# A change to a kernel

A Trainium2 kernel in raw Bass. Each change is traced through the code before it is run; then its result is given, and at the end why.

## The inputs

The reference program's inputs, by name, type and shape:

~~~text
x: float32 [2, 256, 512]
ctx_4096: float32 [2, 512, 512]
L0_attn_Wq: float32 [512, 4096]
L0_attn_bq: float32 [4096]
L0_attn_Wk: float32 [512, 4096]
L0_attn_bk: float32 [4096]
L0_attn_Wv: float32 [512, 4096]
L0_attn_bv: float32 [4096]
L0_attn_Wo: float32 [4096, 512]
L0_attn_bo: float32 [512]
L0_attn_gq: float32 [4096]
L0_attn_gk: float32 [4096]
L0_xattn_x1_scale: float32 [1]
L0_xattn_x1_zp: float32 [1]
L0_xattn_x2_scale: float32 [1]
L0_xattn_x2_zp: float32 [1]
L0_ffn_base_W: float32 [512, 512]
L0_ffn_base_b: float32 [512]
L0_ffn_router_W: float32 [15, 512]
L0_ffn_router_b: float32 [15]
L0_ffn_A: float32 [8, 16, 512]
L0_ffn_B: float32 [8, 512, 16]
L0_ffn_expert_map: int32 [15]
~~~

## The kernel

This version passes the check below. Parts that the changes do not touch are left out, as marked.

~~~python
from contextlib import ExitStack
import concourse.bass as bass
from concourse import mybir
F32 = mybir.dt.float32
F32R = mybir.dt.float32r
BF16 = mybir.dt.bfloat16
I32 = mybir.dt.int32
ALU = mybir.AluOpType
ACT = mybir.ActivationFunctionType
AX = mybir.AxisListType
P = 128
B, S, D = 2, 256, 512
T = B * S
NT = T // P
NC = D // P
SKV = 512
NH, DH = 32, 128
NP = NH // 2
NS = 2 * NH
PW = 2 * DH
INNER = NH * DH
NE, RK, NR = 8, 16, 15
RA = P + NR + 1
# ... lines 24 to 30 left out
def decoder_layer(nc, x, ctx_t, wk, wq, wv, wo, bk, bq, bv, bo, gk, gq, qscal, ra_w, base_b, router_b, bm_w,
                  expert_map, out):
    st = ExitStack()
    with st:
        def sem(name):
            return st.enter_context(nc.semaphore(name))
        def bank(name, shape, dt=F32):
# ... lines 38 to 48 left out
        def here(name, shape, dt, at=None):
            return place(name, shape, dt, at)[0]
        xnt_hi = here("xnt_hi", [P, NC, T], F32R)
        xnt_lo = here("xnt_lo", [P, NC, T], F32R)
        k_all, k_at = place("k_all", [P, NH, T], F32)
        q_all, q_at = place("q_all", [P, NH, T], F32)
# ... lines 55 to 62 left out
        o_hi = here("o_hi", [P, T], F32R)
        o_lo = here("o_lo", [P, T], F32R)
        wo_hi = here("wo_hi", [P, D], F32R)
        wo_lo = here("wo_lo", [P, D], F32R)
        raw, raw_at = place("raw", [P, 4, 512], F32)
        probs = here("probs", [P, 2, 2, S], F32, raw_at + 2 * 2048)
        w_hi = here("w_hi", [P, 2, NC * PW], F32R)
        w_lo = here("w_lo", [P, 2, NC * PW], F32R)
# ... lines 71 to 76 stand in the diff
        g_c = here("g_c", [P, NH], F32)
# ... lines 78 to 91 left out
        qc = here("qc", [P, 8], F32)
        assert top[0] <= nc.sbuf_usable_end, (top[0], nc.sbuf_usable_end)
        half = NT * PW * 4
# ... lines 95 to 100 left out
        KS = T * 4
        ctx_f = here("ctx_f", [P, B * NC, SKV], F32, q_at)
# ... lines 103 to 108 stand in the diff
        em_i = here("em_i", [P, NR], I32, k_at + 12 * KS + 64)
        bb_b = here("bb_b", [P, D], F32, k_at + 14 * KS)
        wo_30_hi = here("wo_30_hi", [P, D], F32R, k_at + 5 * KS)
        wo_30_lo = here("wo_30_lo", [P, D], F32R, k_at + 6 * KS)
        k_31_hi = here("k_31_hi", [P, T], F32R, k_at + 7 * KS)
# ... lines 114 to 126 stand in the diff
        emf = here("emf", [P, NR], F32, small_at)
# ... lines 128 to 140 left out
        rsd = here("rsd", [P, NT], F32, small_at + 5632)
# ... lines 142 to 146 left out
        wo_last_hi = here("wo_last_hi", [P, D], F32R, q_at + 22 * KS)
        wo_last_lo = here("wo_last_lo", [P, D], F32R, q_at + 23 * KS)
        wo_last_f = here("wo_last_f", [P, D], F32, k_at + 4 * KS)
        o_last_hi = here("o_last_hi", [P, T], F32R, q_at + 24 * KS)
        o_last_lo = here("o_last_lo", [P, T], F32R, q_at + 25 * KS)
        hwt_hi = here("hwt_hi", [P, NT, P], F32R, qh_at)
        hwt_lo = here("hwt_lo", [P, NT, P], F32R, ql_at)
        acc = [bank(f"acc{t}", [P, D]) for t in range(NT)]
        p_v = bank("p_v", [P, 2, PW])
        p_s = bank("p_s", [P, 2, S])
        p_t = bank("p_t", [P, 2, S])
# ... lines 158 to 167 stand in the diff
        ln_shift = sem("ln_shift")
# ... lines 169 to 173 left out
        w_hi_done = sem("w_hi_done")
        w_lo_dve = sem("w_lo_dve")
        w_lo_pool = sem("w_lo_pool")
# ... lines 177 to 192 left out
        exp_done = sem("exp_done")
# ... lines 194 to 197 left out
        pt_lo_done = sem("pt_lo_done")
        pv_done = sem("pv_done")
        o_hi_done = sem("o_hi_done")
        o_lo_done = sem("o_lo_done")
        v_ready = sem("v_ready")
        v_hi_done = sem("v_hi_done")
        v_lo_done = sem("v_lo_done")
# ... lines 205 to 208 left out
        ctx_back = sem("ctx_back")
# ... lines 210 to 214 left out
        map_landed = sem("map_landed")
# ... lines 216 to 221 stand in the diff
        wo_last_done = sem("wo_last_done")
# ... lines 223 to 230 stand in the diff
        linear_done = sem("linear_done")
        q1_done = sem("q1_done")
        q1t_ready = sem("q1t_ready")
# ... lines 234 to 242 stand in the diff
        base_b_added = sem("base_b_added")
# ... lines 244 to 257 left out
        hwt_lo_done = sem("hwt_lo_done")
# ... lines 259 to 267 stand in the diff
        def head(a, h):
# ... lines 269 to 277 left out
        def _(sp):
# ... lines 279 to 284 left out
            def load_heads(w, i, before):
                for r in range(4):
                    sp.wait_ge(w_lo_dve, before + 4 * i + r - 3)
                    sp.dma_start(raw[:, r, :], w[bass.ds(4 * i + r, 1)].rearrange("a p n -> (a p) n")
                                 ).then_inc(w_landed[r], 16)
            sp.dma_start(qs_b[:], qscal.partition_broadcast(P)).then_inc(qs_landed, 16)
            for i in range(1, NH // 4):
                load_heads(wk, i, 0)
                if i <= NT:
                    g = slice(2 * (i - 1), 2 * i)
                    sp.dma_start(ctx_f[:, g, :], ctx_t[:, g, :]).then_inc(ctx_landed[i - 1], 16)
                if i == NT:
                    sp.dma_start(bo_b[:], bo.partition_broadcast(P)).then_inc(x_bo_landed, 16)
                    for t in range(NT):
# ... lines 299 to 305 stand in the diff
                             ).then_inc(w_landed[n], 16)
            def load_wo(h):
                sp.dma_start(raw[:, 1, :], wo[bass.ds(h, 1)].rearrange("a p n -> (a p) n")
                             ).then_inc(w_landed[1], 16)
            for n in range(4):
                sp.wait_ge(w_lo_dve, U1 - 3 + n if n < 2 else U1 + n - 1)
# ... lines 312 to 330 left out
            sp.dma_start(ra_f[:], ra_w).then_inc(ra_landed, 16)
            sp.dma_start(bm_f[:], bm_w).then_inc(bm_landed, 16)
            sp.dma_start(bb_b[:], base_b.partition_broadcast(P)).then_inc(base_b_landed, 16)
            sp.dma_start(rb_b[:], router_b.partition_broadcast(P)).then_inc(router_b_landed, 16)
            sp.dma_start(em_i[:], expert_map.partition_broadcast(P)).then_inc(map_landed, 16)
            pair_loads(11)
# ... lines 337 to 342 stand in the diff
            for n, (t, cols, y) in enumerate(out_parts()):
# ... lines 344 to 384 stand in the diff
            pe.wait_ge(x3_normed, t + 1)
            for c in range(NC):
                mm = pe.transpose(acc[t][:, c * P:(c + 1) * P], xn[:, t, c * P:(c + 1) * P], ident[:])
            mm.then_inc(x3t_ready, 1)
        def low_rank(pe, t):
# ... lines 390 to 393 left out
            for c in range(NC):
                pe.matmul(acc[t][:, 0:2 * RA], xnt_hi[:, c, tt], ra_hl[:, c, :, :].rearrange("p g n -> p (g n)"),
                          start=(c == 0), stop=False, skip_group_check=True)
                mm = pe.matmul(acc[t][:, 0:RA], xnt_lo[:, c, tt], ra_hl[:, c, 0, :], start=False,
                               stop=(c == NC - 1), skip_group_check=True)
            mm.then_inc(low_rank_ready, 1)
        def base_out(pe, t, chunks=range(NC), halves=(0, 1)):
            tt = slice(t * P, (t + 1) * P)
            if t == 0 and chunks[0] == 0:
                pe.wait_ge(w_lo_pool, NS - 1)
            if t < 2:
                pe.wait_ge(x2_done, 3 + t)
# ... lines 406 to 412 stand in the diff
                for c in chunks:
                    hi, lo = [w[:, g, c * PW:(c + 1) * PW] for w in (w_hi, w_lo)]
# ... lines 415 to 418 left out
        def _(pe):
# ... lines 420 to 448 left out
            def project(i, r, before):
# ... lines 450 to 455 left out
                for c in range(NC):
                    pe.matmul(p_flat[2 + n], hi[:, c, :], xnt_hi[:, c, :], start=(c == 0), stop=False)
                    pe.matmul(p_flat[2 + n], lo[:, c, :], xnt_hi[:, c, :], start=False, stop=False)
                    mm = pe.matmul(p_flat[2 + n], hi[:, c, :], xnt_lo[:, c, :], start=False, stop=(c == NC - 1))
                mm.then_inc(proj_ready, 1)
            def sum_squares(sums, dst, n):
                pe.wait_ge(summed, n)
                for t in range(NT):
                    mm = pe.matmul(dst[:, t:t + 1], sums[:, t * P:(t + 1) * P], ones[:, 0:1],
                                   start=True, stop=True)
                mm.then_inc(ssq_ready, 1)
            first_unit()
            for r in range(1, 4):
                project(0, r, 0)
# ... lines 470 to 477 stand in the diff
            pe.wait_ge(diag_made, NT)
            pe.matmul(p_flat[1], ones[:], diag[:].rearrange("p t n -> p (t n)"), start=True, stop=True
# ... lines 480 to 483 left out
            def scores(h, b, s=None):
# ... lines 485 to 501 left out
            def transpose_probs(s, b):
                pe.wait_ge(p_normed, s + 1)
                for m in range(2):
                    for a in range(2):
                        mm = pe.transpose(p_t[:, m, a * P:(a + 1) * P],
                                          probs[:, b, a, m * P:(m + 1) * P], ident[:])
                mm.then_inc(pt_ready, 1)
# ... lines 509 to 523 left out
            def project_out(h, b):
                if b == 0:
                    pe.wait_ge(o_lo_done, h + 1)
                    pe.wait_ge(w_lo_pool, 2 * h + 2)
                for t in (2 * b, 2 * b + 1):
                    tt = slice(t * P, (t + 1) * P)
                    pe.matmul(acc[t][:], o_hi[:, tt], wo_hi[:], start=False, stop=False, skip_group_check=True)
                    pe.matmul(acc[t][:], o_lo[:, tt], wo_hi[:], start=False, stop=False, skip_group_check=True)
                    mm = pe.matmul(acc[t][:], o_hi[:, tt], wo_lo[:], start=False, stop=False,
# ... lines 533 to 547 stand in the diff
                    mm = pe.matmul(acc[t][:], oh[:, tt], wl[:], start=False, stop=(w == 1), skip_group_check=True)
                    if w == 1:
                        mm.then_inc(x1_ready, 1)
            def probs_v(s, within, b, par, half):
                pe.wait_ge(pt_lo_done, s + 1)
# ... lines 553 to 559 stand in the diff
                mm.then_inc(pv_done, 1)
            def pair(p, par, first=False):
                for j in range(4):
# ... lines 563 to 571 left out
                    else:
                        v_tile(p + 1, j, 1 - par, w_lo_pool, 4 * p - 1)
                    if not (first and j < 2):
                        project_out(h - 1, b)
# ... lines 576 to 602 stand in the diff
            scores(0, 0)
            v_tile(0, 2, 0, w_lo_dve, U1 + 2)
# ... lines 605 to 610 left out
                pair(2 * i + 2, 0)
# ... lines 612 to 652 stand in the diff
                          ).then_inc(y_ready, 1)
        @block.scalar
        def _(act):
            def weights_hi(i, r, before, landed):
                u = before + 4 * i + r
                act.wait_ge(w_landed[r], 16 * (landed + i + 1))
                if not peeled(u, 0, 2):
                    act.wait_ge(proj_ready, u - 1)
                act.copy(w_hi[:, r % 2, 0:NC * DH], raw[:, r, :]).then_inc(w_hi_done, 1)
            def take(i, r, before, dst, bias):
# ... lines 663 to 671 left out
                else:
                    act.activation(head(dst, h), p_flat[2 + r % 2], ACT.Identity, bias=column(bias, h))
                    act.activation(square[:, r % 2, :], p_flat[2 + r % 2], ACT.Square, bias=column(bias, h)
# ... lines 675 to 680 stand in the diff
                               bias=x_bias[:, t:t + 1]).then_inc(ln_done_act, 1)
# ... lines 682 to 697 left out
            for r in range(4):
# ... lines 699 to 701 left out
                else:
                    if r == 2:
# ... lines 704 to 710 stand in the diff
            def pair_weights_hi(n, buf, half_, landed):
                act.wait_ge(w_landed[n], 16 * (NH // 2 + landed))
                act.copy(w_hi[:, buf, half_ * 512:(half_ + 1) * 512], raw[:, n, :]).then_inc(w_hi_done, 1)
            def split_k_hi(h):
                act.copy(k_hi[:], head(k_all, h)).then_inc(kq_hi, 1)
            def split_q_hi(h):
                act.copy(q_hi[:], head(q_all, h)).then_inc(kq_hi, 1)
            def v_half_hi(pair, e, par):
                act.wait_ge(v_ready, 2 * pair + e + 1)
                act.copy(v_hi[:, par, 2 * e:2 * e + 2, :], p_v[:]).then_inc(v_hi_done, 1)
            def exps(s, b, n):
                act.wait_ge(nb_done, s + 1)
                for a in range(2):
                    act.activation(probs[:, n, a, :], p_s[:, a, :], ACT.Exp, bias=nbias[:, n, a:a + 1],
                                   scale=rq_t[:, 2 * b + a:2 * b + a + 1], accum_out=rsum[:, n, a:a + 1]
                                   ).then_inc(exp_done, 1)
# ... lines 727 to 735 left out
            pair_weights_hi(0, 1, 0, 2)
            v_half_hi(0, 0, 0)
# ... lines 738 to 752 stand in the diff
                act.activation(o_hi[:], p_o[:], ACT.Identity, bias=column(bv_c, h - 1)).then_inc(o_hi_done, 1)
            def late_hi(n):
                if n == 0:
                    act.wait_ge(wo_last_landed, 16)
                    act.copy(wo_last_hi[:], wo_last_f[:]).then_inc(wo_last_hi_done, 1)
# ... lines 758 to 767 left out
            def probs_hi(s):
                act.wait_ge(pt_ready, s + 1)
                act.copy(pt_hi[:], p_t[:]).then_inc(pt_hi_done, 1)
            def pair(p, par):
                for j in range(4):
# ... lines 773 to 786 left out
                    if b == 1:
# ... lines 788 to 792 left out
                        act.copy(wo_hi[:], raw[:, 1, :]).then_inc(w_hi_done, 1)
                    else:
                        pair_weights_hi(0, par, j // 2, 3 + 2 * p + j // 2)
# ... lines 796 to 819 stand in the diff
                pair(2 * i + 1, 1)
# ... lines 821 to 824 left out
            def linear(t):
# ... lines 826 to 837 stand in the diff
                act.activation(xn[:, t, :], x_res[:, t, :], ACT.Identity, scale=rstd[:, t:t + 1],
                               bias=cb[:, t:t + 1]).then_inc(x3_normed, 1)
            def x3_hi(t):
# ... lines 841 to 861 stand in the diff
            normalise(3)
            x3_hi(2)
# ... lines 864 to 875 left out
        def _(pool):
# ... lines 877 to 910 left out
            def pair_chunk_lo(buf, half_, slot, n):
                cols = slice(half_ * 512, (half_ + 1) * 512)
                chunk_lo(w_lo[:, buf, cols], w_hi[:, buf, cols], slot, n)
# ... lines 914 to 927 left out
            def pair(p, par):
                for j in range(4):
# ... lines 930 to 935 left out
                    if peeled(p, NP - 5, NP - 4) and j == 0:
                        pool.memset(ones_b[:], 1.0).then_inc(ones_b_made, 1)
            def last_pair():
# ... lines 939 to 945 stand in the diff
                pair(2 * i + 2, 0)
# ... lines 947 to 957 stand in the diff
            pool.wait_ge(base_b_landed, 16)
            pool.wait_ge(x3_normed, NT)
            for t in range(NT):
                pool.tensor_tensor(x_res[:, t, :], x_res[:, t, :], bb_b[:], ALU.add).then_inc(base_b_added, 1)
        @block.vector
        def _(dve):
# ... lines 964 to 969 left out
            def later(ins):
                nonlocal links
                links += 1
                ins.then_inc(chain, 1)
                return links
            def done(n):
                dve.wait_ge(chain, n)
# ... lines 977 to 1011 left out
            def weights_lo(i, r, before):
                dve.wait_ge(w_hi_done, before + 4 * i + r + 1)
                n = r % 2
                dve.tensor_tensor(w_lo[:, n, 0:NC * DH], raw[:, r, :], w_hi[:, n, 0:NC * DH], ALU.subtract
                                  ).then_inc(w_lo_dve, 1)
# ... lines 1017 to 1043 left out
            def quantise_ctx(g, step):
                n = slice(2 * g, 2 * g + 2)
                c = ctx_f[:, n, :]
                if step == 0:
                    dve.wait_ge(ctx_landed[g], 16)
                    dve.tensor_scalar(c, c, qc[:, 1:2], qs_b[:, 3:4], ALU.mult, ALU.add).then_inc(ctx_step, 1)
                elif step == 1:
                    dve.wait_ge(ctx_step, 2 * g + 1)
                    dve.tensor_scalar(c, c, QMIN, QMAX, ALU.max, ALU.min).then_inc(ctx_step, 1)
                else:
# ... lines 1054 to 1059 stand in the diff
                dve.tensor_tensor(acc[t][:], xb[:, t, :], bo_b[:], ALU.add).then_inc(acc_seeded, 1)
            for i in range(1, NH // 4):
                for r in range(4):
                    weights_lo(i, r, 0)
                    n = 4 * (i - 1) + r - 3
                    if n < 0:
                        if r == 2:
# ... lines 1067 to 1079 stand in the diff
            dve.wait_ge(rms_done, 1)
            for t in range(NT):
                dve.tensor_scalar(diag[:, t, :], ident[:], rk_t[:, t:t + 1], None, ALU.mult).then_inc(diag_made, 1)
# ... lines 1083 to 1092 left out
            def slot_max(s, b, n):
                dve.wait_ge(scores_ready, s + 1)
                dve.tensor_reduce(nmax[:, n, :], p_s[:], AX.X, ALU.max, negate=True).then_inc(max_done, 1)
                dve.wait_ge(max_done, s + 1)
                dve.tensor_tensor(nbias[:, n, :], nmax[:, n, :], rq_t[:, 2 * b:2 * b + 2], ALU.mult
                                  ).then_inc(nb_done, 1)
            def slot_norm(s, n):
                dve.wait_ge(exp_done, 2 * s + 2)
                dve.reciprocal(rinv[:, n, :], rsum[:, n, :]).then_inc(rinv_done, 1)
                dve.wait_ge(rinv_done, s + 1)
                dve.tensor_scalar(probs[:, n, 0, :], probs[:, n, 0, :], rinv[:, n, 0:1], None, ALU.mult)
                dve.tensor_scalar(probs[:, n, 1, :], probs[:, n, 1, :], rinv[:, n, 1:2], None, ALU.mult
                                  ).then_inc(p_normed, 1)
            def v_half_lo(pair, e, par):
                dve.wait_ge(v_hi_done, 2 * pair + e + 1)
                dve.tensor_tensor(v_lo[:, par, 2 * e:2 * e + 2, :], p_v[:], v_hi[:, par, 2 * e:2 * e + 2, :],
                                  ALU.subtract).then_inc(v_lo_done, 1)
            def out_lo(h):
                dve.wait_ge(o_hi_done, h + 1)
                dve.scalar_tensor_tensor(out=o_lo[:], in0=p_o[:], scalar=column(bv_c, h), in1=o_hi[:],
                                         op0=ALU.add, op1=ALU.subtract).then_inc(o_lo_done, 1)
# ... lines 1114 to 1130 left out
            v_half_lo(0, 1, 0)
            def last_out_lo(n):
# ... lines 1133 to 1140 stand in the diff
                    dve.wait_ge(wo_last_hi_done, 1)
                    dve.tensor_tensor(wo_last_lo[:], wo_last_f[:], wo_last_hi[:], ALU.subtract
# ... lines 1143 to 1156 left out
            def probs_lo(s):
                dve.wait_ge(pt_hi_done, s + 1)
                dve.tensor_tensor(pt_lo[:], p_t[:], pt_hi[:], ALU.subtract).then_inc(pt_lo_done, 1)
# ... lines 1160 to 1189 left out
            def pair_coefficients(g):
                a = slice(2 * g, 2 * g + 2)
                dve.wait_ge(rstd_ready, g + 1)
                link(dve.tensor_scalar(cs[:, a], rstd[:, a], qc[:, 0:1], None, ALU.mult))
                link(dve.tensor_tensor(cm[:, a], mv[:, a, 0], cs[:, a], ALU.mult))
                dve.tensor_scalar(cb[:, a], cm[:, a], -1.0, qs_b[:, 1:2], ALU.mult, ALU.add).then_inc(coef_ready, 1)
# ... lines 1196 to 1214 stand in the diff
                return later(dve.bn_stats(stats[:, t, :], x_res[:, t, :]))
            def variance3(t, n):
                done(n)
                link(dve.bn_aggr(mv[:, t, :], stats[:, t, :]))
                dve.tensor_scalar(vare[:, t:t + 1], mv[:, t, 1:2], EPS_LN, None, ALU.add).then_inc(var_ready, 1)
            def bias3(t):
                dve.wait_ge(rstd_ready, 3 + t)
                dve.scalar_tensor_tensor(out=cb[:, t:t + 1], in0=mv[:, t, 0:1], scalar=-1.0,
                                         in1=rstd[:, t:t + 1], op0=ALU.mult, op1=ALU.mult).then_inc(coef_ready, 1)
            def x3_lo(t):
                dve.wait_ge(x3_hi_done, t + 1)
# ... lines 1226 to 1276 stand in the diff
            row_part()
            x3_lo(2)
            x3_lo(3)
            dve.wait_ge(router_b_landed, 16)
            def logits(t):
                dve.wait_ge(low_rank_ready, t + 1)
# ... lines 1283 to 1373 left out
~~~

## The check

Each version is built for the chip and then run in the instruction-level simulator with its race detector on. The run must end, and the outputs must be finite and agree with the reference within bounds. A version can fail by a data race, a semaphore race, a deadlock, NaN or inf, wrong values, a read of memory that it has not written, or a refusal by the build. The simulator fills memory that was never written with NaN and refuses most reads of bytes that still belong to an earlier tile. The race detector takes semaphore waits and drains, with what follows from them, as order. Queue order serves between TensorE's matmuls and transposes, except in the row-tile case below; on another engine it does not order a compute instruction's write after an earlier compute instruction's read, whatever the distance. It also counts as data races, when nothing orders them, two engines on one PSUM bank and 32-partition quadrant, reads included; two matmuls from different row tiles of one tiling mode into one bank and quadrant; and two Pool instructions in which different Q7 cores both read or both write the same 16 partitions, the cores being counted from each operand's start partition. A wait on an engine's compute instruction covers its earlier compute instructions. Most reads of SBUF or PSUM bytes last written under another tensor's name are refused, padding included.

## Change 1, to the kernel above

~~~diff
--- before.py
+++ after.py
@@ -71,6 +71,7 @@
         ident = here("ident", [P, P], F32)
         ident_r = here("ident_r", [P, P], F32R)
         ones = here("ones", [P, P], F32)
+        ones_r = here("ones_r", [P, P], F32R)
         bk_c = here("bk_c", [P, NH], F32)
         bq_c = here("bq_c", [P, NH], F32)
         bv_c = here("bv_c", [P, NH], F32)
@@ -103,6 +104,10 @@
         ctx_k = here("ctx_k", [P, B * NC, SKV], BF16, q_at + 8 * KS)
         xb = here("xb", [P, NT, D], F32, q_at + 12 * KS)
         bo_b = here("bo_b", [P, D], F32, q_at + 20 * KS)
+        ctx_sum = here("ctx_sum", [P, B, SKV], F32R, q_at + 16 * KS)
+        ctx_part = here("ctx_part", [P, 2 * B, SKV], F32, q_at + 24 * KS)
+        corr_f = here("corr_f", [P, B, SKV], F32, q_at + 22 * KS)
+        corr_kept = nc.dram_tensor("corr_kept", (P, B, SKV), F32, kind="Internal").ap()
         ctx_kept = nc.dram_tensor("ctx_kept", (P, B * NC, SKV), BF16, kind="Internal").ap()
         x_res = here("x_res", [P, NT, D], F32, k_at)
         rb_b = here("rb_b", [P, NR], F32, k_at + 12 * KS)
@@ -114,13 +119,14 @@
         k_31_lo = here("k_31_lo", [P, T], F32R, k_at + 8 * KS)
         q_31_hi = here("q_31_hi", [P, T], F32R, k_at + 9 * KS)
         q_31_lo = here("q_31_lo", [P, T], F32R, k_at + 10 * KS)
+        o_30_hi = here("o_30_hi", [P, T], F32R, k_at + 11 * KS)
+        o_30_lo = here("o_30_lo", [P, T], F32R, k_at + 13 * KS)
         bm_f = here("bm_f", [P, D], F32, k_at + 15 * KS)
         ra_f = here("ra_f", [P, NC * RA], F32, k_at + 16 * KS)
         ctx_q = here("ctx_q", [P, B * NC, SKV], BF16, k_at + 18 * KS)
         xn = here("xn", [P, NT, D], F32, q_at)
         q1t = here("q1t", [P, NT, NC, P], BF16, q_at + 6 * KS)
-        corr_hi = here("corr_hi", [P, B, SKV], F32R, q_at + 8 * KS)
-        corr_lo = here("corr_lo", [P, B, SKV], F32R, q_at + 4 * KS)
+        corr = here("corr", [P, B, SKV], F32, q_at + 8 * KS)
         hw = here("hw", [P, NT, P], F32, q_at + 10 * KS)
         ones_b = here("ones_b", [P, P], BF16, q_at + 11 * KS)
         small_at = q_at + 12 * KS
@@ -158,10 +164,15 @@
         p_o = bank("p_o", [P, T])
         p_flat = [p_v[:].rearrange("p a b -> p (a b)"), p_s[:].rearrange("p a b -> p (a b)"),
                   p_t[:].rearrange("p a b -> p (a b)"), p_o[:]]
+        last_o_bank = [p_flat[3][:, 0:S], p_flat[0][:, 0:S]]
+        product_bank = [p_flat[3], p_flat[0], p_flat[3], p_flat[0]]
+        q1t_bank = [p_flat[1], p_flat[2], p_flat[1], p_flat[2]]
+        y_bank = [p_flat[3], p_flat[0], p_flat[1], p_flat[2]]
         x_landed = [sem(f"x_landed{t}") for t in range(NT)]
         const_landed = sem("const_landed")
         w_landed = [sem(f"w_landed{r}") for r in range(4)]
         consts_made = sem("consts_made")
+        ones_r_made = sem("ones_r_made")
         ln_rstd = sem("ln_rstd")
         ln_var = sem("ln_var")
         ln_done = sem("ln_done")
@@ -216,6 +227,12 @@
         wo_last_landed = sem("wo_last_landed")
         stored = sem("stored")
         ctx_step = sem("ctx_step")
+        sum_step = sem("sum_step")
+        ctx_summed = sem("ctx_summed")
+        col_sums_ready = sem("col_sums_ready")
+        corr_made = sem("corr_made")
+        corr_kept_out = sem("corr_kept_out")
+        corr_back = sem("corr_back")
         chain = sem("chain")
         acc_seeded = sem("acc_seeded")
         wo_last_hi_done = sem("wo_last_hi_done")
@@ -223,8 +240,6 @@
         x1_ready = sem("x1_ready")
         ones_b_made = sem("ones_b_made")
         ctx_quantised = sem("ctx_quantised")
-        col_sums_ready = sem("col_sums_ready")
-        col_part_done = sem("col_part_done")
         var_ready = sem("var_ready")
         rstd_ready = sem("rstd_ready")
         coef_ready = sem("coef_ready")
@@ -234,9 +249,6 @@
         q1t_out = sem("q1t_out")
         row_part_done = sem("row_part_done")
         product_ready = sem("product_ready")
-        col_lo_done = sem("col_lo_done")
-        col_part_added = sem("col_part_added")
-        x1_kept = sem("x1_kept")
         row_sums_ready = sem("row_sums_ready")
         x2_done = sem("x2_done")
         x3_normed = sem("x3_normed")
@@ -259,9 +271,9 @@
         y_ready = sem("y_ready")
         out_done = sem("out_done")
         def last_halves():
-            return [p_flat[NT - 1][:, 0:PW], acc[1][:, 0:PW]]
+            return [y_bank[NT - 1][:, 0:PW], acc[1][:, 0:PW]]
         def out_parts():
-            whole = [(t, slice(0, D), p_flat[t]) for t in range(NT - 1)]
+            whole = [(t, slice(0, D), y_bank[t]) for t in range(NT - 1)]
             return whole + [(NT - 1, slice(g * PW, (g + 1) * PW), half) for g, half in enumerate(last_halves())]
         def peeled(n, first, end):
             return isinstance(n, int) and first <= n < end
@@ -299,7 +311,11 @@
                         sp.dma_start(xb[:, t, :], x[t]).then_inc(x_bo_landed, 16)
             sp.wait_ge(ctx_quantised, B * NC // 2)
             sp.dma_start(ctx_kept, ctx_k[:]).then_inc(ctx_kept_out, 16)
-            with sp.Fori(0, NH // 4) as i:
+            load_heads(wq, 0, NH)
+            load_heads(wq, 1, NH)
+            sp.wait_ge(corr_made, B)
+            sp.dma_start(corr_kept, corr_f[:]).then_inc(corr_kept_out, 16)
+            with sp.Fori(2, NH // 4) as i:
                 load_heads(wq, i, NH)
             def load_wv(pair, c, n):
                 sp.dma_start(raw[:, n, :], wv[bass.ds(2 * pair + c, 1)].rearrange("a p n -> (a p) n")
@@ -337,6 +353,8 @@
             sp.wait_ge(scores_ready, 2 * 22)
             sp.wait_ge(ctx_kept_out, 16)
             sp.dma_start(ctx_q[:], ctx_kept).then_inc(ctx_back, 16)
+            sp.wait_ge(corr_kept_out, 16)
+            sp.dma_start(corr[:], corr_kept).then_inc(corr_back, 16)
             for p in range(12, NP - 1):
                 pair_loads(p)
             pair_loads(NP - 1)
@@ -344,41 +362,36 @@
                 sp.wait_ge(out_done, n + 1)
                 sp.dma_start(out[t][:, cols], xn[:, t, cols]).then_inc(stored, 16)
             sp.wait_ge(stored, 16 * (NT + 1))
-        def column_sums(pe, b):
-            if b == 0:
-                pe.wait_ge(ctx_back, 16)
-                pe.wait_ge(ones_b_made, 1)
+        def transpose_q1(pe, t):
+            if t == 0:
+                pe.wait_ge(exp_done, 2 * NS)
+            elif t == 1:
+                pe.wait_ge(pt_lo_done, NS)
+            else:
+                pe.wait_ge(q1t_out, t - 1)
+            pe.wait_ge(q1_done, t + 1)
             for c in range(NC):
-                mm = pe.matmul(p_flat[b], ones_b[:], ctx_q[:, b * NC + c, :], start=(c == 0), stop=(c == NC - 1))
-            mm.then_inc(col_sums_ready, 1)
-        def add_column_part(pe, t):
-            if t % 2 == 0:
-                pe.wait_ge(col_lo_done, t // 2 + 1)
-            pe.wait_ge(linear_done, t + 1)
-            pe.matmul(acc[t][:], ident_r[:], corr_hi[:, t // 2, :], start=False, stop=False, skip_group_check=True)
-            pe.matmul(acc[t][:], ident_r[:], corr_lo[:, t // 2, :], start=False, stop=True, skip_group_check=True
-                      ).then_inc(col_part_added, 1)
-        def transpose_q1(pe, t):
-            pe.wait_ge(q1_done, t + 1)
-            if t >= 2:
-                pe.wait_ge(q1t_out, t - 1)
-            for c in range(NC):
-                mm = pe.transpose(p_flat[2 + t % 2][:, c * P:(c + 1) * P], xn[:, t, c * P:(c + 1) * P], ident[:])
+                mm = pe.transpose(q1t_bank[t][:, c * P:(c + 1) * P], xn[:, t, c * P:(c + 1) * P], ident[:])
             mm.then_inc(q1t_ready, 1)
         def quant_product(pe, t):
+            if t == 0:
+                pe.wait_ge(ctx_back, 16)
+                pe.wait_ge(o_lo_done, NH + 1)
+            elif t == 1:
+                pe.wait_ge(o_lo_done, NH + 2)
+            else:
+                pe.wait_ge(x2_done, t - 1)
             pe.wait_ge(q1t_out, t + 1)
-            if t >= 2:
-                pe.wait_ge(x2_done, t - 1)
-            elif t == 1:
-                pe.wait_ge(col_lo_done, 2)
             for c in range(NC):
-                mm = pe.matmul(p_flat[t % 2], q1t[:, t, c, :], ctx_q[:, t // 2 * NC + c, :], start=(c == 0),
+                mm = pe.matmul(product_bank[t], q1t[:, t, c, :], ctx_q[:, t // 2 * NC + c, :], start=(c == 0),
                                stop=(c == NC - 1))
             mm.then_inc(product_ready, 1)
         def row_sums(pe):
+            pe.wait_ge(q1t_out, NT)
+            pe.wait_ge(ones_b_made, 1)
             for t in range(NT):
                 for c in range(NC):
-                    mm = pe.matmul(p_flat[3][:, t:t + 1], q1t[:, t, c, :], ones_b[:, 0:1],
+                    mm = pe.matmul(q1t_bank[3][:, t:t + 1], q1t[:, t, c, :], ones_b[:, 0:1],
                                    start=(c == 0), stop=(c == NC - 1))
             mm.then_inc(row_sums_ready, 1)
         def transpose_x3(pe, t):
@@ -406,7 +419,7 @@
             elif t == 3:
                 pe.wait_ge(row_part_done, 1)
             if t < NT - 1:
-                groups = [(p_flat[t].rearrange("p (g n) -> p g n", g=2), slice(0, 2))]
+                groups = [(y_bank[t].rearrange("p (g n) -> p g n", g=2), slice(0, 2))]
             else:
                 groups = [(last_halves()[g], slice(g, g + 1)) for g in halves]
             for dst, g in groups:
@@ -470,8 +483,13 @@
             with pe.Fori(1, NH // 4) as i:
                 for r in range(4):
                     project(i, r, 0)
+            pe.wait_ge(ones_r_made, 1)
+            for b in range(B):
+                pe.wait_ge(ctx_summed, b + 1)
+                pe.matmul(p_flat[b], ones_r[:], ctx_sum[:, b, :], start=True, stop=True).then_inc(col_sums_ready, 1)
             project(0, 0, NH)
             project(0, 1, NH)
+            pe.wait_ge(corr_made, B)
             sum_squares(acc_k, p_flat[0], NH)
             project(0, 2, NH)
             project(0, 3, NH)
@@ -533,15 +551,16 @@
                                    skip_group_check=True)
                 if b == 1:
                     mm.then_inc(wo_used, 1)
-            def project_last(n):
+            def project_last(n, tiles=range(2)):
                 w, b = n % 2, n // 2
                 pe.wait_ge(o_lo_done, NH - 1 + n)
                 if w == 0:
                     pe.wait_ge(w_lo_pool, NS - 3)
                 else:
                     pe.wait_ge(wo_last_done, 1)
-                oh, ol, wh, wl = ((o_hi, o_lo, wo_30_hi, wo_30_lo), (o_last_hi, o_last_lo, wo_last_hi, wo_last_lo))[w]
-                for t in (2 * b, 2 * b + 1):
+                oh, ol, wh, wl = ((o_30_hi, o_30_lo, wo_30_hi, wo_30_lo),
+                                  (o_last_hi, o_last_lo, wo_last_hi, wo_last_lo))[w]
+                for t in [2 * b + i for i in tiles]:
                     tt = slice(t * P, (t + 1) * P)
                     pe.matmul(acc[t][:], oh[:, tt], wh[:], start=False, stop=False, skip_group_check=True)
                     pe.matmul(acc[t][:], ol[:, tt], wh[:], start=False, stop=False, skip_group_check=True)
@@ -553,7 +572,7 @@
                 for m in range(2):
                     cols = slice(within * DH, (within + 1) * DH)
                     vh, vl = v_hi[:, par, 2 * b + m, cols], v_lo[:, par, 2 * b + m, cols]
-                    dst = p_o[:, half * S:(half + 1) * S]
+                    dst = half if not isinstance(half, int) else p_o[:, half * S:(half + 1) * S]
                     pe.matmul(dst, vh, pt_hi[:, m, :], start=(m == 0), stop=False)
                     pe.matmul(dst, vl, pt_hi[:, m, :], start=False, stop=False)
                     mm = pe.matmul(dst, vh, pt_lo[:, m, :], start=False, stop=(m == 1))
@@ -576,27 +595,38 @@
                     if j == 0:
                         pe.wait_ge(v_lo_done, 2 * p + 2)
                     probs_v(s, j // 2, b, par, b)
+            def last_scores(s):
+                j = s - (NS - 4)
+                scores(NH - 2 + j % 2, j // 2, s)
+            def last_probs_v(s):
+                j = s - (NS - 4)
+                probs_v(s, j % 2, j // 2, 1, last_o_bank[j % 2])
             def last_pair():
-                for j in range(4):
-                    s = NS - 4 + j
-                    if j < 3:
-                        scores(NH - 2 + (j + 1) % 2, (j + 1) // 2, s + 1)
-                    transpose_probs(s, j % 2)
-                    if j == 0:
-                        v_tile(NP - 1, 3, 1, w_lo_pool, 0, range(NC - 1, NC))
-                    if j == 3:
-                        column_sums(pe, 0)
-                    if j < 2:
-                        project_out(NH - 3, j)
-                    if j > 0:
-                        project_last(j - 1)
-                    if j == 0:
-                        pe.wait_ge(v_lo_done, NH - 1)
-                    if j == 2:
-                        pe.wait_ge(v_lo_done, NH)
-                    probs_v(s, j % 2, j // 2, 1, j % 2)
-                column_sums(pe, 1)
-                project_last(3)
+                s = NS - 4
+                last_scores(s + 1)
+                transpose_probs(s, 0)
+                v_tile(NP - 1, 3, 1, w_lo_pool, 0, range(NC - 1, NC))
+                last_scores(s + 2)
+                pe.wait_ge(v_lo_done, NH - 1)
+                pe.wait_ge(o_lo_done, NH - 2)
+                last_probs_v(s)
+                transpose_probs(s + 1, 1)
+                project_out(NH - 3, 0)
+                pe.wait_ge(v_lo_done, NH)
+                last_probs_v(s + 1)
+                last_scores(s + 3)
+                transpose_probs(s + 2, 0)
+                project_last(0)
+                project_last(1)
+                last_probs_v(s + 2)
+                transpose_probs(s + 3, 1)
+                project_out(NH - 3, 1)
+                pe.wait_ge(o_lo_done, NH)
+                last_probs_v(s + 3)
+                project_last(2)
+                project_last(3, range(0, 1))
+                transpose_q1(pe, 0)
+                project_last(3, range(1, 2))
             v_tile(0, 0, 0, w_lo_dve, U1 + 2)
             v_tile(0, 1, 0, w_lo_dve, U1 + 2)
             sum_squares(acc_q, p_flat[2], U1)
@@ -612,41 +642,35 @@
             for p in range(NP - 5, NP - 1):
                 pair(p, p % 2)
             last_pair()
-            transpose_q1(pe, 0)
-            add_column_part(pe, 0)
-            add_column_part(pe, 1)
             quant_product(pe, 0)
             transpose_q1(pe, 1)
             quant_product(pe, 1)
-            add_column_part(pe, 2)
             transpose_q1(pe, 2)
-            add_column_part(pe, 3)
             transpose_q1(pe, 3)
+            transpose_x3(pe, 0)
             quant_product(pe, 2)
-            transpose_x3(pe, 0)
             quant_product(pe, 3)
             row_sums(pe)
+            low_rank(pe, 0)
             transpose_x3(pe, 1)
-            low_rank(pe, 0)
-            base_out(pe, 0, range(0, 2))
+            base_out(pe, 0)
             transpose_x3(pe, 2)
-            base_out(pe, 0, range(2, NC))
+            low_rank(pe, 1)
             transpose_x3(pe, 3)
-            low_rank(pe, 1)
+            base_out(pe, 1, range(0, 2))
             low_rank(pe, 2)
             low_rank(pe, 3)
-            base_out(pe, 1)
+            base_out(pe, 1, range(2, NC))
             base_out(pe, 2)
+            base_out(pe, 3, halves=(0,))
             pe.wait_ge(hw_done, 1)
             for t in range(NT):
                 mm = pe.transpose(acc[0][:, t * P:(t + 1) * P], hw[:, t, :], ident[:])
             mm.then_inc(hwt_ready, 1)
-            base_out(pe, 3, halves=(0,))
+            base_out(pe, 3, halves=(1,))
             pe.wait_ge(rab_lo_done, 2)
             pe.wait_ge(hwt_lo_done, 1)
             for n, (t, cols, y) in enumerate(out_parts()):
-                if n == NT:
-                    base_out(pe, 3, halves=(1,))
                 pe.matmul(y, hwt_hi[:, t, :], bm_hi[:, cols], start=False, stop=False, skip_group_check=True)
                 pe.matmul(y, hwt_lo[:, t, :], bm_hi[:, cols], start=False, stop=False, skip_group_check=True)
                 pe.matmul(y, hwt_hi[:, t, :], bm_lo[:, cols], start=False, stop=True, skip_group_check=True
@@ -675,6 +699,7 @@
                                    ).then_inc(squared, 1)
             act.wait_ge(consts_made, 1)
             act.copy(ident_r[:], ident[:])
+            act.copy(ones_r[:], ones[:]).then_inc(ones_r_made, 1)
             def normalise_x(t):
                 act.wait_ge(ln_shift, t // 2 + 1)
                 act.activation(xin[:, t, :], xin[:, t, :], ACT.Identity, scale=rstd[:, t:t + 1],
@@ -704,7 +729,12 @@
                         act.wait_ge(acc_seeded, NT)
                         act.wait_ge(ctx_kept_out, 16)
                     take(0, r - 2, NH, q_all, bq_c)
-            with act.Fori(1, NH // 4) as i:
+            with act.Fori(1, 3) as i:
+                for r in range(4):
+                    weights_hi(i, r, NH, NH // 4)
+                    take(i if r >= 2 else i - 1, (r - 2) % 4, NH, q_all, bq_c)
+            act.wait_ge(corr_kept_out, 16)
+            with act.Fori(3, NH // 4) as i:
                 for r in range(4):
                     weights_hi(i, r, NH, NH // 4)
                     take(i if r >= 2 else i - 1, (r - 2) % 4, NH, q_all, bq_c)
@@ -738,15 +768,11 @@
             pair_weights_hi(1, 1, 1, 2)
             exps(0, 0, 0)
             v_half_hi(0, 1, 0)
-            def column_part(b):
-                act.wait_ge(col_sums_ready, b + 1)
-                act.activation(corr_hi[:, b, :], p_flat[b], ACT.Copy, scale=qc[:, 3:4]
-                               ).then_inc(col_part_done, 1)
             def last_out_hi(n):
                 act.wait_ge(pv_done, NS - 3 + n)
                 cols = slice(n // 2 * S, (n // 2 + 1) * S)
                 h = NH - 2 + n % 2
-                act.activation((o_hi, o_last_hi)[n % 2][:, cols], p_o[:, n % 2 * S:(n % 2 + 1) * S], ACT.Identity,
+                act.activation((o_30_hi, o_last_hi)[n % 2][:, cols], last_o_bank[n % 2], ACT.Identity,
                                bias=bv_c[:, h:h + 1]).then_inc(o_hi_done, 1)
             def head_out_hi(h):
                 act.wait_ge(pv_done, 2 * h)
@@ -796,24 +822,24 @@
                     if b == 1 and peeled(s, 47, 56):
                         late_hi((s - 47) // 2)
             def last_pair():
-                p = NP - 1
-                for j in range(4):
-                    s = NS - 4 + j
-                    if j == 0:
-                        head_out_hi(NH - 2)
-                    else:
-                        last_out_hi(j - 1)
-                    probs_hi(s)
-                    if j < 3:
-                        exps(s + 1, (j + 1) // 2, (j + 1) % 2)
-                    if j == 0:
-                        act.wait_ge(w_landed[1], 16 * (NH // 2 + 3 + 2 * p))
-                        act.copy(wo_30_hi[:], raw[:, 1, :]).then_inc(w_hi_done, 1)
-                        v_half_hi(NP - 1, 1, 1)
-                        pair_weights_hi(0, 1, 0, 3 + 2 * p)
-                    elif j == 2:
-                        pair_weights_hi(0, 1, 1, 4 + 2 * p)
-                column_part(0)
+                s = NS - 4
+                landed = 3 + 2 * (NP - 1)
+                head_out_hi(NH - 2)
+                probs_hi(s)
+                exps(s + 1, 0, 1)
+                v_half_hi(NP - 1, 1, 1)
+                act.wait_ge(w_landed[1], 16 * (NH // 2 + landed))
+                act.copy(wo_30_hi[:], raw[:, 1, :]).then_inc(w_hi_done, 1)
+                probs_hi(s + 1)
+                exps(s + 2, 1, 0)
+                last_out_hi(0)
+                pair_weights_hi(0, 1, 0, landed)
+                last_out_hi(1)
+                probs_hi(s + 2)
+                exps(s + 3, 1, 1)
+                probs_hi(s + 3)
+                last_out_hi(2)
+                pair_weights_hi(0, 1, 1, landed + 1)
                 last_out_hi(3)
             pair(0, 0)
             with act.Fori(0, (NP - 6) // 2) as i:
@@ -826,12 +852,9 @@
                 act.wait_ge(coef_ready, t // 2 + 1)
                 act.activation(xn[:, t, :], acc[t][:], ACT.Relu, scale=cs[:, t:t + 1], bias=cb[:, t:t + 1]
                                ).then_inc(linear_done, 1)
-            def keep_x1(t):
-                act.wait_ge(col_part_added, t + 1)
-                act.copy(x_res[:, t, :], acc[t][:]).then_inc(x1_kept, 1)
             def q1_out(t):
                 act.wait_ge(q1t_ready, t + 1)
-                act.activation(q1t[:, t, :, :].rearrange("p c n -> p (c n)"), p_flat[2 + t % 2], ACT.Identity,
+                act.activation(q1t[:, t, :, :].rearrange("p c n -> p (c n)"), q1t_bank[t], ACT.Identity,
                                bias=qc[:, 7:8]).then_inc(q1t_out, 1)
             def normalise(t):
                 act.wait_ge(coef_ready, 3 + t)
@@ -841,21 +864,16 @@
                 act.wait_ge(x3t_ready, t + 1)
                 act.copy(xnt_hi[:, :, t * P:(t + 1) * P], acc[t][:].rearrange("p (c n) -> p c n", c=NC)
                          ).then_inc(x3_hi_done, 1)
-            column_part(1)
             linear(0)
             linear(1)
             q1_out(0)
-            keep_x1(0)
-            keep_x1(1)
             q1_out(1)
             linear(2)
             linear(3)
-            keep_x1(2)
+            normalise(0)
             q1_out(2)
-            normalise(0)
             q1_out(3)
             x3_hi(0)
-            keep_x1(3)
             normalise(1)
             x3_hi(1)
             normalise(2)
@@ -939,7 +957,6 @@
                 n = 4 + 4 * (NP - 1)
                 chunk_lo(wo_30_lo[:], wo_30_hi[:], 1, n)
                 pair_chunk_lo(1, 0, 0, n + 1)
-                pair_chunk_lo(1, 1, 0, n + 2)
             pair(0, 0)
             with pool.Fori(0, (NP - 6) // 2) as i:
                 pair(2 * i + 1, 1)
@@ -947,11 +964,14 @@
             for p in range(NP - 5, NP - 1):
                 pair(p, p % 2)
             last_pair()
-            for g in range(2):
+            def pair_rstd(g):
                 pool.wait_ge(var_ready, g + 1)
                 pool.tensor_tensor(rstd[:, 2 * g:2 * g + 2], vare[:, 2 * g:2 * g + 2], mhalf[:, 0:2], ALU.pow
                                    ).then_inc(rstd_ready, 1)
+            pair_rstd(0)
+            pair_chunk_lo(1, 1, 0, 4 + 4 * (NP - 1) + 2)
             mark_experts()
+            pair_rstd(1)
             for t in range(NT):
                 pool.wait_ge(var_ready, 3 + t)
                 pool.tensor_tensor(rstd[:, t:t + 1], vare[:, t:t + 1], mhalf[:, 0:1], ALU.pow).then_inc(rstd_ready, 1)
@@ -1054,6 +1074,19 @@
                     dve.wait_ge(ctx_step, 2 * g + 2)
                     dve.tensor_scalar(ctx_k[:, n, :], c, ROUND, ROUND + MID, ALU.add, ALU.subtract
                                       ).then_inc(ctx_quantised, 1)
+            def sum_ctx(b, step):
+                if step < 2:
+                    dve.wait_ge(ctx_quantised, 2 * b + step + 1)
+                    n = b * NC + 2 * step
+                    dve.tensor_tensor(ctx_part[:, 2 * b + step, :], ctx_k[:, n, :], ctx_k[:, n + 1, :], ALU.add
+                                      ).then_inc(sum_step, 1)
+                else:
+                    dve.wait_ge(sum_step, 2 * b + 2)
+                    dve.tensor_tensor(ctx_sum[:, b, :], ctx_part[:, 2 * b, :], ctx_part[:, 2 * b + 1, :], ALU.add
+                                      ).then_inc(ctx_summed, 1)
+            def make_corr(b):
+                dve.wait_ge(col_sums_ready, b + 1)
+                dve.tensor_scalar(corr_f[:, b, :], p_flat[b], qc[:, 3:4], None, ALU.mult).then_inc(corr_made, 1)
             def seed_acc(t):
                 if t == 0:
                     dve.wait_ge(x_bo_landed, 16 * (NT + 1))
@@ -1067,13 +1100,18 @@
                             quant_constants()
                     elif n < 12:
                         quantise_ctx(n // 3, n % 3)
-                    elif n < 24 and n % 3 == 0:
-                        seed_acc(n // 3 - 4)
+                    elif n < 18:
+                        sum_ctx((n - 12) // 3, n % 3)
+                    elif n < 22:
+                        seed_acc(n - 18)
             def mean_squares(src, n):
                 dve.wait_ge(ssq_ready, n)
                 dve.tensor_scalar(ssq[:], src[:, 0:NT], 1.0 / INNER, EPS_RMS, ALU.mult, ALU.add
                                   ).then_inc(ssq_out, 1)
-            for r in range(3):
+            weights_lo(0, 0, NH)
+            make_corr(0)
+            make_corr(1)
+            for r in range(1, 3):
                 weights_lo(0, r, NH)
             mean_squares(p_flat[0], 1)
             weights_lo(0, 3, NH)
@@ -1133,8 +1171,8 @@
                 dve.wait_ge(o_hi_done, NH - 1 + n)
                 cols = slice(n // 2 * S, (n // 2 + 1) * S)
                 h = NH - 2 + n % 2
-                dve.scalar_tensor_tensor(out=(o_lo, o_last_lo)[n % 2][:, cols], in0=p_o[:, n % 2 * S:(n % 2 + 1) * S],
-                                         scalar=bv_c[:, h:h + 1], in1=(o_hi, o_last_hi)[n % 2][:, cols],
+                dve.scalar_tensor_tensor(out=(o_30_lo, o_last_lo)[n % 2][:, cols], in0=last_o_bank[n % 2],
+                                         scalar=bv_c[:, h:h + 1], in1=(o_30_hi, o_last_hi)[n % 2][:, cols],
                                          op0=ALU.add, op1=ALU.subtract).then_inc(o_lo_done, 1)
             def late_lo(n):
                 if n == 0:
@@ -1196,19 +1234,19 @@
             def quantise(t):
                 dve.wait_ge(linear_done, t + 1)
                 dve.tensor_scalar(xn[:, t, :], xn[:, t, :], QMAX, ROUND, ALU.min, ALU.add).then_inc(q1_done, 1)
-            def second_sum(t):
-                dve.wait_ge(x1_kept, t + 1)
+            def add_correction(t):
+                if t == 0:
+                    dve.wait_ge(corr_back, 16)
+                dve.wait_ge(x1_ready, t + 1)
+                return later(dve.tensor_tensor(x_res[:, t, :], acc[t][:], corr[:, t // 2, :], ALU.add))
+            def second_sum(t, n):
+                done(n)
                 dve.wait_ge(product_ready, t + 1)
-                dve.scalar_tensor_tensor(out=x_res[:, t, :], in0=p_flat[t % 2], scalar=qc[:, 2:3],
+                dve.scalar_tensor_tensor(out=x_res[:, t, :], in0=product_bank[t], scalar=qc[:, 2:3],
                                          in1=x_res[:, t, :], op0=ALU.mult, op1=ALU.add).then_inc(x2_done, 1)
-            def column_lo(b):
-                dve.wait_ge(col_part_done, b + 1)
-                dve.scalar_tensor_tensor(out=corr_lo[:, b, :], in0=p_flat[b], scalar=qc[:, 3:4],
-                                         in1=corr_hi[:, b, :], op0=ALU.mult, op1=ALU.subtract
-                                         ).then_inc(col_lo_done, 1)
             def row_part():
                 dve.wait_ge(row_sums_ready, 1)
-                dve.tensor_scalar(rsd[:], p_flat[3][:, 0:NT], qc[:, 5:6], qc[:, 6:7], ALU.mult, ALU.add
+                dve.tensor_scalar(rsd[:], q1t_bank[3][:, 0:NT], qc[:, 5:6], qc[:, 6:7], ALU.mult, ALU.add
                                   ).then_inc(row_part_done, 1)
             def stats3(t):
                 dve.wait_ge(x2_done, t + 1)
@@ -1226,51 +1264,53 @@
                 tt = slice(t * P, (t + 1) * P)
                 dve.tensor_tensor(xnt_lo[:, :, tt], acc[t][:].rearrange("p (c n) -> p c n", c=NC),
                                   xnt_hi[:, :, tt], ALU.subtract).then_inc(x3_lo_done, 1)
+            slot_max(NS - 3, 0, 1)
             out_lo(NH - 3)
-            slot_max(NS - 3, 0, 1)
             probs_lo(NS - 4)
             slot_norm(NS - 3, 1)
-            last_out_lo(0)
+            v_half_lo(NP - 1, 1, 1)
             slot_max(NS - 2, 1, 0)
             probs_lo(NS - 3)
             slot_norm(NS - 2, 0)
-            v_half_lo(NP - 1, 1, 1)
+            last_out_lo(0)
+            slot_max(NS - 1, 1, 1)
             last_out_lo(1)
-            slot_max(NS - 1, 1, 1)
             probs_lo(NS - 2)
+            slot_norm(NS - 1, 1)
             stats1(0)
-            slot_norm(NS - 1, 1)
-            last_out_lo(2)
-            probs_lo(NS - 1)
             n = stats1(1)
             pair_variance(0, n)
-            column_lo(0)
+            probs_lo(NS - 1)
+            last_out_lo(2)
+            pair_coefficients(0)
+            c0 = add_correction(0)
             last_out_lo(3)
-            pair_coefficients(0)
-            column_lo(1)
             quantise(0)
+            c1 = add_correction(1)
+            quantise(1)
             stats1(2)
             n = stats1(3)
             pair_variance(1, n)
-            quantise(1)
-            second_sum(0)
+            second_sum(0, c0)
+            n0 = stats3(0)
             pair_coefficients(1)
-            n0 = stats3(0)
             variance3(0, n0)
+            second_sum(1, c1)
             quantise(2)
-            second_sum(1)
             bias3(0)
             quantise(3)
             n1 = stats3(1)
+            c2 = add_correction(2)
             variance3(1, n1)
-            second_sum(2)
+            c3 = add_correction(3)
+            x3_lo(0)
             bias3(1)
+            second_sum(2, c2)
+            second_sum(3, c3)
             n2 = stats3(2)
             variance3(2, n2)
-            x3_lo(0)
-            second_sum(3)
+            n3 = stats3(3)
             bias3(2)
-            n3 = stats3(3)
             variance3(3, n3)
             x3_lo(1)
             bias3(3)
~~~

### Trace

1. The hunks, in order.
- SBUF/DRAM: new `ones_r` (512 B), `ctx_sum` (q slots 16–17), `ctx_part` (24–27), `corr_f` (22–23), DRAM `corr_kept`. A slot is KS = 2048 B.
- `o_30_hi`/`o_30_lo` at k slots 11 and 13; `corr` (q slots 8–9) replaces `corr_hi`/`corr_lo`.
- Bank tables `last_o_bank`, `product_bank`, `q1t_bank`, `y_bank`.
- Seven semaphores added; five declarations removed, one of them only moved.
- SP: two wq trips peeled, `corr_f` stored, `corr` loaded back.
- PE: `column_sums` and `add_column_part` removed; new waits in `transpose_q1`, `quant_product`, `row_sums`; early column-sum matmuls into `p_flat[0..1]`; `last_pair` and tail reordered.
- ACT: `ones_r` copy, split loop, reordered `last_pair`, `column_part` and `keep_x1` removed.
- Pool: the last `pair_chunk_lo` moves after `pair_rstd(0)`.
- DVE: `sum_ctx`, `make_corr`, later `seed_acc`, new `add_correction`, reordered tail.

2. `sum_ctx`. n runs up to 4·6+3−3 = 24. n = 12..14 gives b = 0, 15..17 gives b = 1, 18..21 seeds acc 0..3. For b = 1, step 1: wait `ctx_quantised` 4, chunks 6 and 7, which `quantise_ctx(3)` wrote. The final add waits `sum_step` 2b+2. The inputs are quantised integers in BF16, so the sums of four are small integers. DVE writing F32R into SBUF and an all-F32R matmul of 512 columns into one bank are legal operands. The indices match.

3. Early PSUM use. PE writes `p_flat[b]` after `ctx_summed` b+1 and `ones_r_made`. `make_corr(b)` waits `col_sums_ready` b+1. Can `sum_squares(acc_k, p_flat[0], NH)` or the `diag` matmul into `p_flat[1]` overwrite the sums early? `pe.wait_ge(corr_made, B)` stands before both. The line that writes `ones` is left out.

4. Can q heads overwrite the new buffers? ACT writes heads 0–1 after `acc_seeded` 4, which covers every earlier DVE instruction, `sum_ctx` included. The first loop (i = 1, 2) writes heads 2–9, over `ctx_k` slots 8–9, already released by `acc_seeded` and `ctx_kept_out`. Heads 10 and up follow `act.wait_ge(corr_kept_out, 16)`, which follows `corr_made` 2 and so PE's read of `ctx_sum`. Slots 16–17 and 22–27 are protected by that wait.

5. A cycle there? The store is issued after `load_heads(wq, 1, NH)`, whose last wait is `w_lo_dve` 36. That needs `weights_lo(0, 3, NH)`, behind `mean_squares`, behind `corr_made`, behind the column sums that need only `ctx_summed`. ACT's `corr_kept_out` wait comes after i = 2, later than the store. Nothing loops back.

6. `corr` is written by DMA after `scores_ready` 44 and `corr_kept_out`; q heads 8–9 are consumed by then. Its first read waits `corr_back` 16.

7. Last pair, s = 60..63, bank by bank.
- `probs_v(60)` writes `p_o`; `o_lo_done` 30 (from `out_lo(29)`) frees it.
- `probs_v(61)` writes `p_v`; `v_lo_done` 32 frees it and implies `v_hi_done` 32.
- `probs_v(62)` writes `p_o` after `project_last(0)` waited `o_lo_done` 31.
- `probs_v(63)` writes `p_v` after `o_lo_done` 32.
- Each `transpose_probs(s+1)` follows the `pt_lo_done` s+1 wait in `probs_v(s)`.
- `o_hi_done` counts 30, then 31..34, matching `NH - 1 + n`.
- `o_hi` stays intact for the late `project_out(29, 1)` because head 30 now goes to `o_30_hi`, written by `last_out_hi(0)` and `(2)` before its reads.
- `project_out(29, 0)` precedes `project_last(1)`, and `project_out(29, 1)` precedes `project_last(3)`, so `x1_ready` marks full sums.
The waits inside `scores` are left out. With them releasing `p_s` on `exp_done`, the three queues run through without a cycle.

8. Pool. `pair_rstd(0)` needs `var_ready` 1, which DVE gives before `probs_lo(63)`. The moved `pair_chunk_lo` needs ACT's second `pair_weights_hi`, behind `pv_done` 63 only. `base_out` waits `w_lo_pool` 63 for it. This holds.

9. Waits lost with the removed blocks. In the old code the users of `acc[t]` formed a chain: `linear(t)`, then `linear_done`, `add_column_part`, `col_part_added`, `keep_x1` on ACT. The new reader is DVE:
`dve.wait_ge(corr_back, 16)`, `dve.wait_ge(x1_ready, t + 1)`, `dve.tensor_tensor(x_res[:, t, :], acc[t][:], corr[:, t // 2, :], ALU.add)`.
ACT still reads the same bank:
`act.wait_ge(coef_ready, t // 2 + 1)`, `act.activation(xn[:, t, :], acc[t][:], ACT.Relu, ...)`.
Does anything order these two reads?

10. t = 0. DVE order: `pair_coefficients(0)` (raises `coef_ready` to 1), `c0 = add_correction(0)`, `last_out_lo(3)`, `quantise(0)`.
- DVE before ACT? The waits of ACT up to `linear(0)` are `pv_done` 64, `w_landed` and `coef_ready` 1. `pv_done` 64 rests on `pt_lo_done` 64 and `o_lo_done` 33 at most, both from DVE instructions ahead of `add_correction(0)`. `coef_ready` 1 comes from the instruction just before it. None covers it.
- ACT before DVE? The first `linear_done` wait is in `quantise(0)`, after `add_correction(0)`. The last ACT event DVE has seen is `o_hi_done` 33, earlier than `linear(0)`.
Both instructions read all 128 partitions of bank `acc[0]`. The Trainium skill, PSUM — Partial Sum Buffer, states that a ScalarE read and a VectorE read on one bank and quadrant collide, and the check counts such a pair as a data race. The pair is unordered on every schedule.

11. t = 1. `add_correction(1)` follows `quantise(0)`, which waits `linear_done` 1 only; `linear(1)` gives 2, awaited in `quantise(1)`, one call too late. A second unordered pair, on `acc[1]`. For t = 2 and 3 the calls follow `quantise(3)` with `linear_done` 4, so those two are ordered.

12. Remaining banks. `transpose_q1(0)` into `p_s` waits `exp_done` 128; `(1)` into `p_t` waits `pt_lo_done` 64; t ≥ 2 wait `q1t_out`. `quant_product(0)` into `p_o` waits `o_lo_done` 33, `(1)` into `p_v` waits 34. `row_sums` into `p_t` waits `q1t_out` 4. `base_out` 0 and 1 wait `x2_done` 3 and 4 for `p_o` and `p_v`; t = 3 waits `row_part_done`. `transpose_x3(t)` follows `x3_normed`, downstream of `add_correction(t)`. These agree with the new tables.

13. Space. The growth is 512 B per partition and two semaphores; the total cannot be formed from the printed lines.

14. Weighing. Steps 2 to 8 and 12 close on printed waits, and no build refusal or deadlock shows in the printed lines. The fault met first is the unordered ScalarE and VectorE read of `acc[0]` by `linear(0)` and `add_correction(0)`, followed by the same on `acc[1]`. The forecast is that the run stops on a PSUM bank data race.

Verdict before the run: it fails with a data race (chance of passing: 4 in 100).

### Result

The version failed with a data race.

~~~text
PsumBankConflict: PSUM bank conflict (core 0): Activation READ(acc0) and the earlier DVE READ(acc0) both use PSUM bank 0, partitions 0-31, and nothing orders them: the earlier instruction is DVE instruction #627 and engine Activation is only synchronized with DVE instructions through #626.
Prior Instruction I-4493 : DVE TensorTensor wait:S[x1_ready]>=1 out=[dt.float32@x_res_105_set:[[2048, 128], [1, 512]]] in=[dt.float32@acc0_set:[[512, 128], [1, 512]], dt.float32@corr_122_set:[[1024, 128], [1, 512]]] op=AluOpType.add  update:S[chain]++1
Current Instruction I-3246 : ACT Activation wait:S[coef_ready]>=1 out=[dt.float32@xn_120_set:[[2048, 128], [1, 512]]] in=[dt.float32@acc0_set:[[512, 128], [1, 512]], dt.float32@cb_137_set:[[4, 128], [1, 1]], dt.float32@cs_135_set:[[4, 128], [1, 1]], 0] func=ActivationFunctionType.Relu  update:S[linear_done]++1
~~~

## Trying a fix

Steps 9 to 11 found this. DVE instruction #627 is `add_correction(0)`; the Activation with `coef_ready` 1 is `linear(0)`, synchronized only through #626. A repair must put `linear_done` t + 1 before each correction read, which also closes the `acc[1]` pair.

~~~diff
--- before.py
+++ after.py
@@ -1239,4 +1239,5 @@
                     dve.wait_ge(corr_back, 16)
                 dve.wait_ge(x1_ready, t + 1)
+                dve.wait_ge(linear_done, t + 1)
                 return later(dve.tensor_tensor(x_res[:, t, :], acc[t][:], corr[:, t // 2, :], ALU.add))
             def second_sum(t, n):
~~~

Each DVE read of `acc[t]` now follows the ScalarE read in `linear(t)`. The new risk is a cycle through DVE's wait before `last_out_lo(3)`. ScalarE needs `pv_done` 64 and `coef_ready` 1, which rest on `pt_lo_done` 64, `o_lo_done` 32 and `pair_coefficients(0)`, all ahead of that wait. No count changes. The loads behind `w_landed` are partly left out, and another race in the reordered tail could have been hidden, but a pass is likely. Chance of passing: 85 in 100.

The patched version passed the check.

The run confirms the cure for the ordering (not run on a chip); the `acc[1]` pair was not tested alone. DVE gives up starting corrections 0 and 1 beside `linear`. The "must" is too strong: for tiles 0 and 1, a wait in `linear(t)` for the correction's `chain` count would order the pair the other way round. "Each DVE read of `acc[t]`" is too wide: `stats1(t)`, whose body is left out, must read it before `linear(t)`, since the coefficients that `linear(t)` waits for come from its statistics.

## Why change 1 failed

The rule is the check's, and the Trainium skill, PSUM — Partial Sum Buffer, gives it too: two engines on one bank and quadrant collide, reads included. Before the change the next read of the tile after `linear` was `keep_x1`, on ACT itself.

A chip would likely be harmed (not run): nothing keeps the two reads apart, and that page reports error 1004 and wrong data for colliding readers.

The trace in hindsight. Steps 9 and 10 decided it.

Step 8 is false in "behind `pv_done` 63 only". That copy also follows `probs_hi(s + 3)`, which waits for `pt_ready` 64, and its own `w_landed` wait. No cycle results. Step 5 is false in the same way in "need only `ctx_summed`": the column sums also wait for `ones_r_made`, raised by an early ACT copy, and again no cycle results. Step 10's list of ACT's waits leaves out `nb_done` 64 and `pt_ready` 64, which rest on DVE instructions earlier than `add_correction(0)`, so its conclusion stands.

Step 11's race on `acc[1]` follows from the code but no run showed it: the first check stopped earlier, and the patched version orders both pairs.

Steps 3, 5, 7 and 8 rested partly on left-out lines: the writer of `ones`, the earlier `w_lo_dve` count, the waits in `scores` and the body of `pair_variance`. Step 14's "close on printed waits" was therefore too strong, though the patched version's pass shows no fault there. The run settles step 13: the build accepted the space.

To carry over. When a change moves a read of a PSUM tile from one engine to another, list every other engine that touches that bank and quadrant, readers included, and find a wait that orders each pair. A wait on the producer alone does not order two readers.
